# A change to a kernel

A Trainium2 kernel in raw Bass. Each change is traced through the code before it is run; then its result is given, and at the end why.

## The inputs

From the reference program:

~~~python
kernel_name = 'mk_seq_preln_d1_jaxref_r8_d914cf'
_drawn_inputs = setup_inputs
def setup_inputs(seed: int=0):
    np.random.seed(seed)
    _w = jnp.asarray
    def _L0_attn_setup():
        import jax, jax.numpy as jnp
        import numpy as np
        N_HEADS = 16
        HEAD_DIM = 64
        DIM = 128
        BATCH = 2
        SEQ = 256
        key = jax.random.key(seed)
        ks = jax.random.split(key, 6)
        hd = N_HEADS * HEAD_DIM
        scale_in = 1.0 / np.sqrt(DIM)
        scale_out = 1.0 / np.sqrt(hd)
        return {'x': jax.random.normal(ks[0], (BATCH, SEQ, DIM), dtype=jnp.float32), 'Wq': jax.random.normal(ks[1], (DIM, hd), dtype=jnp.float32) * scale_in, 'Wk': jax.random.normal(ks[2], (DIM, hd), dtype=jnp.float32) * scale_in, 'Wv': jax.random.normal(ks[3], (DIM, hd), dtype=jnp.float32) * scale_in, 'Wo': jax.random.normal(ks[4], (hd, DIM), dtype=jnp.float32) * scale_out, 'bo': jnp.zeros((DIM,), dtype=jnp.float32)}
    _L0_attn_in = _L0_attn_setup()
    def _L0_ffn_setup():
        import jax, jax.numpy as jnp
        import numpy as np
        NUM_EXPERTS = 160
        TOP_K = 8
        ROUTED_SCALE = 2.5
        HIDDEN = 128
        INTER = 64
        key = jax.random.key(seed)
        ks = jax.random.split(key, 7)
        B, S = (1, 256)
        return {'hidden_states': jax.random.normal(ks[0], (B, S, HIDDEN), dtype=jnp.float32), 'router_w': jax.random.normal(ks[1], (NUM_EXPERTS, HIDDEN), dtype=jnp.float32) * 0.02, 'expert_bias': jnp.zeros((NUM_EXPERTS,), dtype=jnp.float32), 'w_gate': jax.random.normal(ks[2], (NUM_EXPERTS, INTER, HIDDEN), dtype=jnp.float32) * 0.02, 'w_down': jax.random.normal(ks[3], (NUM_EXPERTS, HIDDEN, INTER), dtype=jnp.float32) * 0.02, 'w_gate_shared': jax.random.normal(ks[4], (INTER, HIDDEN), dtype=jnp.float32) * 0.02, 'w_down_shared': jax.random.normal(ks[5], (HIDDEN, INTER), dtype=jnp.float32) * 0.02}
    _L0_ffn_in = _L0_ffn_setup()
    _d = {'L0_attn_x': _L0_attn_in['x'], 'L0_attn_Wq': _L0_attn_in['Wq'], 'L0_attn_Wk': _L0_attn_in['Wk'], 'L0_attn_Wv': _L0_attn_in['Wv'], 'L0_attn_Wo': _L0_attn_in['Wo'], 'L0_attn_bo': _L0_attn_in['bo'], 'L0_ffn_router_w': _L0_ffn_in['router_w'], 'L0_ffn_expert_bias': _L0_ffn_in['expert_bias'], 'L0_ffn_w_gate': _L0_ffn_in['w_gate'], 'L0_ffn_w_down': _L0_ffn_in['w_down'], 'L0_ffn_w_gate_shared': _L0_ffn_in['w_gate_shared'], 'L0_ffn_w_down_shared': _L0_ffn_in['w_down_shared']}
    _x0 = _d['L0_attn_x']
    _d['L0_attn_x'] = jax.random.normal(jax.random.fold_in(jax.random.key(seed), 1), (16, 256, 128), dtype=_x0.dtype)
    del _x0
    return _d
def setup_inputs(seed=0):
    import zlib
    import numpy as np
    out = dict(_drawn_inputs(seed))
    spreads = {'L0_attn_bo': (0.0, 0.1), 'L0_ffn_expert_bias': (0.0, 0.578)}
    factors = {'L0_ffn_router_w': 3.685,
     'L0_ffn_w_gate': 3.522,
     'L0_ffn_w_down': 3.508,
     'L0_ffn_w_gate_shared': 3.117,
     'L0_ffn_w_down_shared': 3.07}
    for name, (base, spread) in spreads.items():
        noise = np.random.default_rng([zlib.crc32(name.encode()), seed]).standard_normal(out[name].shape)
        drawn = base * np.exp(spread * noise) if base else spread * noise
        out[name] = jnp.asarray(drawn.astype(out[name].dtype))
    for name, factor in factors.items():
        out[name] = (out[name] * factor).astype(out[name].dtype)
    return out
~~~

## The kernel

This version passes the check below. Parts that the changes do not touch are left out, as marked.

~~~python
import concourse.bass as bass
from concourse import mybir
from contextlib import ExitStack
F32 = mybir.dt.float32
F32R = mybir.dt.float32r
BF16 = mybir.dt.bfloat16
I32 = mybir.dt.int32
U32 = mybir.dt.uint32
ALU = mybir.AluOpType
ACT = mybir.ActivationFunctionType
AX = mybir.AxisListType
P = 128
B, SEQ, D = 16, 256, 128
H, DH = 16, 64
G = H // 2
T = B * SEQ
NT = T // P
TB = SEQ // P
E, INTER, TOPK = 160, 64, 8
ROUTED_SCALE = 2.5
EPS = 1e-5
NSTEP = B * G
HB = 64
NBLK = T * TOPK // HB + 2 * E
GB = 8
RW = GB * HB // P
RING = 4
YR = 4
W_EARLY, W_LATE = 5, 4
ACT_EARLY, ACT_LATE = 7, 28
E_LATE = 20
SEQ_BLK = SEQ * TOPK // HB
SEALED = B - 2
FRESH = E + SEALED * SEQ_BLK
COMBINE_FROM = 10
STORE_LAG = 6
PACE, PACE_HEAD, PACE_FROM = 3, 27, 33
NGRP = NBLK // GB
CLEAR = NBLK * HB // 1024
CLEAR_A = 22
BC = -(-NBLK // P)
TURNS = NGRP // RING
assert NGRP % RING == 0 and (TURNS - COMBINE_FROM) % YR == 0 and NT % YR == 0
assert (E + 2 * SEQ_BLK) * HB <= CLEAR_A * 1024 and CLEAR % 2 == 0 and CLEAR_A % 2 == 0
TILES_BY = [3 * j // 2 for j in range(TURNS - COMBINE_FROM + 1)]
assert RING * COMBINE_FROM >= (E + SEQ_BLK) // GB + RING and TURNS - COMBINE_FROM == B and TILES_BY[-1] % YR == 0
LEAD, LATE_RANKS, LATE_TABLE = 4, 4, 33
TILES = [0, 2, 1, 3, 4, 6, 5, 7]
SCAT = [2, 2, 2, 2, 2, 2, 2, 2]
SCAT_G = 1
W_FIRST = 2 * P
WIN = 3
MARK = 2.0 ** 22
HALF_UP = 0.5 - 0.5 / HB
WIN_LATE = FRESH // P
TABLE_A = 3
assert sum(SCAT) == TB * TOPK and FRESH % (RING * GB) == 0
assert NBLK == FRESH + E + 2 * SEQ_BLK and WIN_LATE + WIN >= BC and TABLE_A <= WIN_LATE
def build(nc, x, wq, wk, wv, wo, bo, rwT, ebias, wgd, wgsT, wdsT, out):
    slot_x = nc.dram_tensor("slot_x", [NBLK * HB, D], F32).ap()
    block_y = nc.dram_tensor("block_y", [NBLK * HB, D], F32).ap()
    ffn_xT = nc.dram_tensor("ffn_xT", [B * D, SEQ], F32).ap()
    with ExitStack() as ctx:
        def sb(name, shape, dt=F32, at=ctx):
            return at.enter_context(nc.sbuf_tensor(name, shape, dt))
        def sem(name):
            return ctx.enter_context(nc.semaphore(name))
        def wait(eng, s, value):
            if not isinstance(value, int) or value > 0:
                eng.wait_ge(s, value)
        def copied_by_dve(n):
            if not isinstance(n, int):
                return W_LATE
            if n < 2:
                return 0
            return W_EARLY if n < ACT_EARLY else GB if n < ACT_LATE else W_LATE
        def act_copies(n):
            if not isinstance(n, int):
                return n - (ACT_LATE - ACT_EARLY)
            return min(n, ACT_EARLY) if n < ACT_LATE else n - (ACT_LATE - ACT_EARLY)
        held = {}
        def wait_apart(eng, s, value):
            if isinstance(value, int):
                wait(eng, s, value)
            else:
                eng.reg_mov(held[eng], value)
                eng.wait_ge(consts, 5)
                eng.wait_ge(s, held[eng])
# ... lines 89 to 98 left out
        xn2_src = sb("xn2_src", [P, TB, D])
        slot_u = sb("slot_u", [P, 2, TB, TOPK], U32)
        actx = ExitStack()
        with actx:
            def sa(name, shape, dt=F32):
                return sb(name, shape, dt, actx)
            rw_sb = sa("rw_sb", [D, E])
            eb_sb = sa("eb_sb", [P, TB, E])
            ones_row = sa("ones_row", [P, E])
            room = sa("room", [P, E])
            last_blk = sa("last_blk", [P, E])
            nb_new = sa("nb_new", [P, E])
            first_new = sa("first_new", [P, E])
            shift = sa("shift", [P, E])
            xn2T = sa("xn2T", [D, SEQ])
            z_sb = sa("z_sb", [P, TB, E])
            repl = sa("repl", [P, TB, E])
            moved = repl
            newest = sa("newest", [P, E])
            mask = sa("mask", [P, TB, E], BF16)
            n_taken = sa("n_taken", [P, 1])
            st2 = sa("st2", [P, TB, 6])
            mv2 = sa("mv2", [P, TB, 2])
            ve2 = sa("ve2", [P, TB])
# ... lines 123 to 130 left out
            blk_num_i = sa("blk_num_i", [P, BC], I32)
            blk_w = sa("blk_w", [P, WIN])
            old_w = sa("old_w", [P, WIN])
            found = sa("found", [P, WIN])
            free = sa("free", [P, WIN])
            fix = sa("fix", [P, WIN])
            top_s = sa("top_s", [P, TB, TOPK])
            top_w = sa("top_w", [P, TB, TOPK])
            top_i = sa("top_i", [P, TB, TOPK], U32)
            slot8 = sa("slot8", [P, TB, TOPK])
            e_of = sa("e_of", [P, TB, TOPK], U32)
            eq = sa("eq", [P, TB, TOPK, TOPK])
            eqw = sa("eqw", [P, TB, TOPK, TOPK])
            w_e = sa("w_e", [P, TB, TOPK])
            wsum = sa("wsum", [P, TB])
            wsc = sa("wsc", [P, TB])
            winv = sa("winv", [P, TB])
            row_a = sa("row_a", [P, TB, TOPK], U32)
            row_b = sa("row_b", [P, TB, TOPK], U32)
# ... lines 150 to 178 left out
        yg = sb("yg", [P, YR, TOPK, D])
# ... lines 180 to 182 left out
        y_b = sb("y_b", [P, 2, RW, D])
# ... lines 184 to 189 left out
        def bank(name, n=1, c=ctx):
            return c.enter_context(nc.psum_tensor(name, [P, n, 512], F32))
        psS = bank("psS", 2)
        psT = bank("psT", 2)
        psY = bank("psY")
        psVM = bank("psVM")
        psO = bank("psO")
        psA = bank("psA")
# ... lines 198 to 202 left out
                xb_ok x1_ok ln2_st ln2_ag ln2_ve ln2_rs ln2_xn x2t_ps x2t_ok x2_st xs_in seal_ok lg_ps z_ok ez_ok den_ok
                pr_ok top_ok rep_ok mask_ok rk_ps d_ok s8_ok su_ok xs_ok eo_ok ti_ok eq_ok eqw_ok
                wc_ok wi_ok wn_ok we_ok wr_ok scat scat_l
                b_ps b_dve b_pool tab_ok new_ok scan_ok fn_ok sh_ok mv_ok dq_ok pl_ok nw_ok st_ok bw_ok ow_ok le_ok fr_ok fx_ok
                be_ok pa_ok pb_ok pab_ok pcd_ok pc_ok pd_ok po_ok
                w_cp wa_cp xt2_ps xt2_ok g_ps h_ok y_ps y_ok
                sh_ps hs_ok sho_ps shared_ok yw_ok y4_ok y2_ok ys_ok yr_ok acc_ok""".split():
            s[name] = sem(name)
        ld = [sem(f"load{i}") for i in range(RING)]
        sty = [sem(f"store_y{i}") for i in range(2)]
        gat = [sem(f"gather{i}") for i in range(YR)]
        gat_last = sem("gather_last")
        sto = [sem(f"store_out{i}") for i in range(YR)]
        def experts_of(eng, n, first=0, count=GB):
            _, chosen = nc.values_load_multi_w_load_instructions(
                blk_i[0:1, bass.ds(n * GB + first, count)], [eng.engine], min_val=0, max_val=E - 1,
                skip_runtime_bounds_check_because="the table holds min(expert, E - 1) of experts from 0")
            return chosen
        def live(b, g, lag, last=NSTEP):
            return not isinstance(b, int) or 0 <= G * b + g - lag < last
        def seq(b, lag):
            return not isinstance(b, int) or 0 <= b - lag < B
        def is_last(b, lag):
            return isinstance(b, int) and b - lag == B - 1
        def sequences(eng, body):
            body(0)
            body(1)
            body(2)
            body(3)
            with eng.Fori(4, B) as b:
                body(b)
            body(B)
            body(B + 1)
            body(B + 2)
        def heads(m, k):
            return m[:, k // 2 * 8 + k % 2:k // 2 * 8 + 8:2, :]
        def probs_transposed(eng, copy, h, g, u):
            wait(eng, s["t_ps"], 2 * u + h + 1)
            wait(eng, s["o_ps"], u - 1)
            copy(pT_sb[:, (g - 3) % 2, h].rearrange("p a t -> p (a t)"), psT[:, h, :]).then_inc(s[f"pt{h}_ok"], 1)
        block = ctx.enter_context(nc.Block())
        @block.sync
        def _(sp):
# ... lines 246 to 262 left out
            def cleared(rows, c, n):
                v = rows.rearrange("(c p k) d -> p c (k d)", p=P, k=8)
                return v[:, bass.ds(c, n), :], zero[:, :].unsqueeze(1).broadcast_to([P, n, 8 * D])
# ... lines 266 to 281 left out
            for i in range(E_LATE // 10):
                sp.dma_start(w_all[:, 10 * i:10 * i + 10], wgd[:, 10 * i:10 * i + 10]).then_inc(s["we_in"], 16)
            sp.wait_ge(s["scat"], 16 * SEALED * TB * TOPK)
            xv = slot_x.rearrange("(n p k) d -> n p (k d)", p=P, k=RW)
            yv = block_y.rearrange("(n p k) d -> n p (k d)", p=P, k=RW)
            def load_group(it, r, first):
                n = RING * it + r
                if not first:
                    sp.wait_ge(s["xt2_ps"], n - RING + 1)
                sp.dma_start(xb[:, r].rearrange("p k d -> p (k d)"),
                             xv[bass.ds(n, 1)].rearrange("o p f -> (o p) f")).then_inc(ld[r], 16)
            def store_y(n, par):
                sp.wait_ge(s["y_ok"], n + 1)
                sp.dma_start(yv[bass.ds(n, 1)].rearrange("o p f -> (o p) f"),
                             y_b[:, par].rearrange("p k d -> p (k d)")).then_inc(sty[par], 16)
            def turn(it, chunk=None):
                for r in range(RING):
                    load_group(it, r, False)
                    store_y(RING * it + (r - STORE_LAG), (r - STORE_LAG) % 2)
                if chunk is not None:
                    wait(sp, s["sh_ps"], chunk)
                    sp.dma_start(xs, xT[chunk]).then_inc(s["xs_in"], 16)
            xT = ffn_xT.rearrange("(b p) t -> b p t", p=D)
            ov = out.rearrange("b s d -> (b s) d").rearrange("(n p) d -> n p d", p=P)
            def store_out(n, r):
                sp.wait_ge(s["acc_ok"], n + 1)
                sp.dma_start(ov[bass.ds(n, 1)].rearrange("o p d -> (o p) d"), acc[:, r, :]).then_inc(sto[r], 16)
            for r in range(RING):
                load_group(0, r, True)
            for r in range(RING):
                load_group(1, r, False)
                if RING + r >= STORE_LAG:
                    store_y(RING + r - STORE_LAG, (r - STORE_LAG) % 2)
            with sp.Fori(2, COMBINE_FROM - 2) as it:
                turn(it)
            sp.wait_ge(s["scat_l"], 16 * (NT - SEALED * TB) * TOPK)
            sp.wait_ge(s["x2_st"], 16 * B)
            for c in range(2):
                turn(COMBINE_FROM - 2 + c, c)
            for j in range(TURNS - COMBINE_FROM):
                turn(COMBINE_FROM + j, j + 2 if j + 2 < B else None)
                for n in range(TILES_BY[max(j - 1, 0)], TILES_BY[j]):
                    store_out(n, n % YR)
            for n in range(NGRP - STORE_LAG, NGRP):
                store_y(n, n % 2)
            for n in range(TILES_BY[-2], TILES_BY[-1]):
                store_out(n, n % YR)
            with sp.Fori(TILES_BY[-1] // YR, NT // YR) as q:
                for k in range(YR):
                    store_out(YR * q + k, k)
            for par in range(2):
                sp.wait_ge(sty[par], 8 * NGRP)
            for r in range(YR):
                sp.wait_ge(sto[r], 16 * (NT // YR))
        @block.tensor
        def _(pe):
            def split_product(dst, wsl, xsl, last):
                for n, (a, c) in enumerate(((0, 0), (0, 1), (1, 0))):
                    m = pe.matmul(dst, wsl[a], xsl[c], start=(n == 0), stop=(n == 2))
                if last is not None:
                    m.then_inc(last, 1)
            def scores(par):
                for qt in range(TB):
                    for h in range(2):
                        r = slice(h * DH, (h + 1) * DH)
                        m = pe.matmul(psS[:, h, qt * SEQ:(qt + 1) * SEQ], qk_sb[r, par, 0, qt * P:(qt + 1) * P],
                                      qk_sb[r, par, 1, :], start=True, stop=True)
                        if qt == TB - 1:
                            m.then_inc(s["s_ps"], 1)
            def body(b, steps=G):
                for g in range(steps):
# ... lines 353 to 365 left out
                    if live(b, g, 3):
                        u = step - 3
                        for h in range(2):
                            wait(pe, s["pn_ok"], 2 * u + 1 + h)
                            wait(pe, s["pna_ok" if h else "pnd_ok"], u + 1)
                            wait(pe, s[f"pt{h}_ok"], u)
                            for qt in range(TB):
# ... lines 373 to 393 left out
                    if g == 1 and isinstance(b, int) and b == B:
                        pe.wait_ge(s["be_ok"], SEALED)
                        pe.wait_ge(s["qk_ok"], NSTEP)
                        table(psY[:, 0, :], 0, TABLE_A)
# ... lines 398 to 439 left out
            def values_read(b, n):
                wait(pe, s["v_ok"], min(G // 2 * b + n, G // 2 * B) if isinstance(b, int) else G // 2 * b + n)
            def ffn_transposes(b):
                wait(pe, s["ln2_xn"], TB * b)
                for i in range(TB):
                    m = pe.transpose(psVM[:, 0, i * P:(i + 1) * P], xn2[:, i, :], ident[:])
                m.then_inc(s["x2t_ps"], 1)
            def logits(b):
                wait(pe, s["x2t_ok"], b)
                for i in range(TB):
                    m = pe.matmul(psVM[:, 0, i * E:(i + 1) * E], xn2T[:, i * P:(i + 1) * P], rw_sb[:],
                                  start=True, stop=True)
                m.then_inc(s["lg_ps"], 1)
            def ranks(ps):
                for i in range(TB):
                    o = ps[:, i * E:(i + 1) * E]
                    m = pe.matmul(o, tri[:], mask[:, i, :], start=True, stop=(i == 0))
                    for j in range(i):
                        m = pe.matmul(o, ones_bf[:], mask[:, j, :], start=False, stop=(j == i - 1))
                o = ps[:, TB * E:(TB + 1) * E]
                for j in range(TB):
                    m = pe.matmul(o, ones_bf[:], mask[:, j, :], start=(j == 0), stop=(j == TB - 1))
                m.then_inc(s["rk_ps"], 1)
            def table(ps, c0, c1):
                for c in range(c0, c1):
                    n = min(P, NBLK - c * P)
                    m = pe.matmul(ps[:, (c - c0) * P:(c - c0) * P + n], blk_e[:, c:c + 1].broadcast_to([P, P]), ident[:, 0:n],
                                  start=True, stop=True)
                m.then_inc(s["b_ps"], 1)
            def input_transpose(b):
                wait(pe, s["ln1_xn"], TB * (b + 1))
                for i in range(TB):
                    m = pe.transpose(psO[:, 0, SEQ + i * P:SEQ + (i + 1) * P], xn1[:, i, :], ident[:])
                m.then_inc(s["xt_ps"], 1)
# ... lines 474 to 483 left out
            def shared_hidden(n):
                pe.wait_ge(s["xs_in"], 16 * (n + 1))
                pe.matmul(psT[0:INTER, 1, 0:SEQ], wgs_sb[:], xs, start=True, stop=True).then_inc(s["sh_ps"], 1)
            def shared_out(n):
                for i in range(TB):
                    m = pe.matmul(psT[:, 0, i * P:(i + 1) * P], hs[:, i * P:(i + 1) * P], wds_sb[:], start=True, stop=True)
                m.then_inc(s["sho_ps"], 1)
            hidden = h_b[:].rearrange("p a k t -> p a (k t)")
            def hidden_place(i):
                c = i % 2 + 2 * (i // 4)
                return slice(i // 2 % 2 * INTER, (i // 2 % 2 + 1) * INTER), slice(c * HB, (c + 1) * HB)
            def transposes(it, r, n):
                par = r % 2
                pe.wait_ge(ld[r], 16 * (it + 1))
                wait(pe, s["xt2_ok"], n - 1)
                for i in range(RW):
                    m = pe.transpose(psT[:, par, i * P:(i + 1) * P], xb[:, r, i, :], ident[:])
                m.then_inc(s["xt2_ps"], 1)
            def gates(r, n, share=True):
                par = r % 2
                pe.wait_ge(s["xt2_ok"], n + 1)
                wait(pe, s["w_cp"], n - 1)
                if share and copied_by_dve(n) < GB:
                    pe.wait_ge(s["wa_cp"], act_copies(n) + 1)
                wait(pe, s["h_ok"], n - 1)
                for i in TILES:
                    half, cols = hidden_place(i)
                    m = pe.matmul(psS[half, par, cols], w_b[:, RING - 1 - r, i, 0:INTER],
                                  xbT[:, par, :, i * P // GB:(i + 1) * P // GB], start=True, stop=True)
                m.then_inc(s["g_ps"], 1)
            def downs(r, n):
                par = r % 2
                ps = ((psY, psVM), (psO, psA))[par]
                wait_apart(pe, s["y_ok"], n - 1)
                wait_apart(pe, s["h_ok"], n + 1)
                for i in TILES:
                    half, cols = hidden_place(i)
                    m = pe.matmul(ps[i // 2 % 2][i % 2 * HB:(i % 2 + 1) * HB, 0, i // 4 * D:(i // 4 + 1) * D],
                                  hidden[half, par, cols], w_b[half, RING - 1 - r, i, INTER:], start=True, stop=True)
                m.then_inc(s["y_ps"], 1)
            def experts(it, chunk=None, share=True):
                for r in range(RING):
                    n = RING * it + r
                    early = n if isinstance(n, int) else None
                    if r == 1 and chunk is not None:
                        pe.wait_ge(s["hs_ok"], chunk + 1)
                    if r == 2 and chunk is not None:
                        pe.wait_ge(s["shared_ok"], chunk + 1)
                    if early == LATE_RANKS + 1:
                        pe.wait_ge(s["d_ok"], B)
                    if early == LATE_TABLE + 1:
                        pe.wait_ge(s["tab_ok"], 2)
                    transposes(it, r, n)
                    if early == 0:
                        continue
                    if early == 1:
                        pe.wait_ge(s["p_ok"], 4 * NSTEP)
                    gates((r - 1) % RING, n - 1, share)
                    if early == 1:
                        ffn_transposes(B)
                        logits(B)
                    if early == LATE_RANKS:
                        pe.wait_ge(s["mask_ok"], B)
                        ranks(psT[:, (r - 1) % 2, :])
                    if early == LATE_TABLE:
                        pe.wait_ge(s["be_ok"], B)
                        table(psT[:, (r - 1) % 2, :], TABLE_A, BC)
                    if r == 0 and chunk is not None:
                        shared_hidden(chunk)
                    if r == 1 and chunk is not None:
                        shared_out(chunk)
                    if early == 1:
                        continue
                    if early == 2:
                        pe.wait_ge(s["z_ok"], B)
                        pe.wait_ge(s["tab_ok"], 1)
                    if early == 3:
                        pe.wait_ge(s["ot_ok"], NSTEP)
                        pe.wait_ge(s["x1_ok"], B)
                    downs((r - 2) % RING, n - 2)
# ... lines 564 to 579 left out
        def _(act):
            def rounded(c, name):
                act.wait_ge(s[f"wq_{name}"], 16)
                act.activation(wq_hi[:, c], wq_sb[:, c], ACT.Copy, scale=DH ** -0.5).then_inc(s["w_hi_ok"], 1)
                act.wait_ge(s[f"wk_{name}"], 16)
                act.copy(wk_hi[:, c], wk_sb[:, c]).then_inc(s["w_hi_ok"], 1)
                act.wait_ge(s[f"wv_{name}"], 16)
                act.copy(wv_hi[:, c], wv_sb[:, c]).then_inc(s["w_hi_ok"], 1)
            rounded(slice(0, W_FIRST), "in")
            rounded(slice(W_FIRST, H * DH), "rest")
            def body(b, steps=G):
                for g in range(steps):
                    step = G * b + g
                    if live(b, g, 0):
                        wait(act, s["yq_ps"], step + 1)
                        wait(act, s["s_ps"], 2 * (step - 1))
                        act.copy(qk_sb[:, g % 2].rearrange("p a t -> p (a t)"), psY[:, 0, :]).then_inc(s["qk_ok"], 1)
                    if live(b, g, 3):
                        for h in range(2):
                            probs_transposed(act, act.copy, h, g, step - 3)
                    if g % 2 == 1 and live(b, g, 0):
                        wait(act, s["v_ps"], G // 2 * b + g // 2 + 1)
                        wait(act, s["o_ps"], step - 3)
                        act.copy(v_sb[:, g // 2 % 2].rearrange("p t a d -> p (t a d)"), psVM[:, 0, :]).then_inc(s["v_ok"], 1)
                    if g == 4 and seq(b, 1):
                        ffn_input(b)
# ... lines 606 to 624 left out
            def ffn_input(b):
                wait(act, s["x2t_ps"], b)
                wait(act, s["lg_ps"], b - 1)
                wait(act, s["x2_st"], 16 * (b - 1))
                act.copy(xn2T[:], psVM[:, 0, 0:SEQ]).then_inc(s["x2t_ok"], 1)
            def keep_input(b):
                wait(act, s["x2t_ok"], b)
                act.dma_start(ffn_xT.rearrange("(b p) t -> b p t", p=D)[bass.ds(b - 1, 1)].rearrange("o p t -> (o p) t"),
                              xn2T[:]).then_inc(s["x2_st"], 16)
            def exponentials(b):
                wait(act, s["z_ok"], b)
                act.activation(z_sb[:], z_sb[:], ACT.Exp, scale=-1.0).then_inc(s["ez_ok"], 1)
# ... lines 637 to 641 left out
            def shared(n):
                act.wait_ge(s["sh_ps"], n + 1)
                wait(act, s["sho_ps"], n)
                act.activation(hs, psT[0:INTER, 1, 0:SEQ], ACT.Silu).then_inc(s["hs_ok"], 1)
            def evac(r, n):
                par = r % 2
                act.wait_ge(s["xt2_ps"], n + 1)
                wait(act, s["g_ps"], n - 1)
                act.copy(xbT[:, par].rearrange("p a t -> p (a t)"), psT[:, par, :]).then_inc(s["xt2_ok"], 1)
            def silu(r, n):
                par = r % 2
                act.wait_ge(s["g_ps"], n + 1)
                wait(act, s["y_ps"], n - 1)
                act.activation(h_b[:, par].rearrange("p k t -> p (k t)"), psS[:, par, 0:GB // 2 * HB],
                               ACT.Silu).then_inc(s["h_ok"], 1)
            def outputs(r, n, first):
                par = r % 2
                act.wait_ge(s["y_ps"], n + 1)
                if not first:
                    act.wait_ge(sty[par], 8 * (n - par))
                for k in range(2):
                    m = act.copy(y_b[:, par, k::2, :], ((psY, psVM), (psO, psA))[par][k][:, 0, 0:RW // 2 * D].rearrange("p (a d) -> p a d", d=D))
                m.then_inc(s["y_ok"], 1)
            def weights_of(r, n):
                first = copied_by_dve(n)
                for i, e in enumerate(experts_of(act, n, first, GB - first), first):
                    m = act.copy(w_b[:, RING - 1 - r, i, :], w_all[:, bass.ds(e, 1), :].rearrange("p o i -> p (o i)"))
                m.then_inc(s["wa_cp"], 1)
            def experts(it, chunk=None, share=True):
                for r in range(RING):
                    n = RING * it + r
                    early = n if isinstance(n, int) else None
                    if early == 0:
                        act.wait_ge(s["tab_ok"], 1)
                        act.wait_ge(s["we_in"], 16 * (E // 10))
                        weights_of(0, 0)
                    evac(r, n)
                    if early == 0:
                        weights_of(1, 1)
                        continue
                    if early == 1:
                        ffn_input(B)
                        keep_input(B)
                        weights_of(2, 2)
                        exponentials(B)
                    silu((r - 1) % RING, n - 1)
                    if r == 0 and chunk is not None:
                        shared(chunk)
                    if early == 1:
                        weights_of(3, 3)
                        continue
                    outputs((r - 2) % RING, n - 2, early in (2, 3))
                    if share and (early is None or early + 2 < NGRP and copied_by_dve(early + 2) < GB):
                        weights_of((r + 2) % RING, n + 2)
            for it in range(LEAD):
                experts(it)
            with act.Fori(LEAD, ACT_LATE // RING - 1) as it:
                experts(it, share=False)
            experts(ACT_LATE // RING - 1)
            with act.Fori(ACT_LATE // RING, COMBINE_FROM - 1) as it:
                experts(it)
            act.wait_ge(s["tab_ok"], 2)
            experts(COMBINE_FROM - 1, 0)
            with act.Fori(COMBINE_FROM, TURNS - 1) as it:
                experts(it, it - (COMBINE_FROM - 1))
            experts(TURNS - 1)
            silu(RING - 1, NGRP - 1)
            for k in (2, 1):
                outputs(RING - k, NGRP - k, False)
        @block.gpsimd
        def _(pool):
            held[pool] = pool.alloc_register("pool_wait")
            pool.memset(ident[:], 0.0).then_inc(s["b_pool"], 1)
            pool.wait_ge(s["b_pool"], 1)
            pool.affine_select(out=ident[:], in_=ident[:], compare_op=ALU.not_equal, fill=1.0, base=0,
                               pattern=[[-1, P]], channel_multiplier=1).then_inc(consts, 1)
            pool.memset(half[:], -0.5).then_inc(consts, 1)
            pool.memset(zero[:], 0.0).then_inc(consts, 1)
# ... lines 720 to 722 left out
            def inverse_deviation(b, which, mv, ve, rs):
                wait_apart(pool, s[which + "_ag"], b + 1)
                pool.tensor_scalar(ve[:], mv[:, :, 1], EPS, 1.0, ALU.add, ALU.mult).then_inc(s[which + "_ve"], 1)
                wait(pool, s[which + "_ve"], b + 1)
                pool.tensor_tensor(rs[:], ve[:], half[:], ALU.pow).then_inc(s[which + "_rs"], 1)
            inverse_deviation(0, "ln1", mv1, ve1, rs1)
            pool.memset(tri[:], 0.0).then_inc(s["b_pool"], 1)
            pool.memset(room[:], -HALF_UP).then_inc(s["b_pool"], 1)
            for t in (last_blk, n_taken):
                pool.memset(t[:], 0.0).then_inc(s["b_pool"], 1)
# ... lines 733 to 766 left out
            def scatter(b, g):
                k = (g - SCAT_G) % G
                lag = 2 if g >= SCAT_G else 3
                if k < len(SCAT) and seq(b, lag):
                    last = is_last(b, lag)
                    if k == 0:
                        wait_apart(pool, s["su_ok"], b - 1)
                        if not last:
                            wait_apart(pool, s["xs_ok"], b - 1)
# ... lines 776 to 780 left out
                    for n in range(k0, k0 + SCAT[k]):
                        i, j = n // TOPK, n % TOPK
                        pool.indirect_dma_start(slot_x, bass.IndirectOffsetOnAxis(ap=slot_u[:, int(last), i, j:j + 1], axis=0),
                                                (xn2 if last else xn2_src)[:, i, :], None).then_inc(s["scat_l" if late else "scat"], 16)
            sequences(pool, body)
            pool.wait_ge(s["po_ok"], SEALED)
            pool.wait_ge(s["x2_st"], 16 * B)
            pool.wait_ge(s["scat"], 16 * SEALED * TB * TOPK)
            pool.wait_ge(s["scat_l"], 16 * (NT - SEALED * TB) * TOPK)
            def gather(n):
                r, b = n % YR, n // TB
                wait(pool, s["ys_ok"], n - YR + 1)
                if n == 2:
                    pool.wait_ge(s["wr_ok"], B)
                    pool.wait_ge(s["po_ok"], B)
                if n % TB == 0:
                    for k in range(2):
                        pool.wait_ge(sty[k], 8 * NGRP if b >= SEALED else 8 * SEQ_BLK // GB * b + 8 * (E + SEQ_BLK) // GB)
                for k in range(TOPK):
                    i = TOPK * n + k
                    if i % PACE == 0:
                        pool.wait_ge(s["xt2_ps"], min(PACE_HEAD + i // 2, PACE_FROM + i // PACE, NGRP))
                    pool.indirect_dma_start(yg[:, r, k, :], None, block_y,
                                            bass.IndirectOffsetOnAxis(ap=pos_u[:, n, k:k + 1], axis=0)
                                            ).then_inc(gat_last if n == NT - 1 and k == TOPK - 1 else gat[r], 16)
            for n in range(NT):
                gather(n)
        @block.vector
        def _(dve):
            def ln_stats(b, which, st, mv):
                if which == "ln2":
                    wait_apart(dve, s["x1_ok"], b + 1)
                for i in range(TB):
                    src = x_res[:, bass.ds(b * TB + i, 1), :].rearrange("p o d -> p (o d)")
                    m = dve.bn_stats(st[:, i, :], src)
                m.then_inc(s[which + "_st"], 1)
                wait_apart(dve, s[which + "_st"], b + 1)
                for i in range(TB):
                    m = dve.bn_aggr(mv[:, i, :], st[:, i, :])
                m.then_inc(s[which + "_ag"], 1)
            def ln_apply(b, which, dst, mv, rs):
                wait(dve, s[which + "_rs"], b + 1)
                for i in range(TB):
                    src = x_res[:, bass.ds(b * TB + i, 1), :].rearrange("p o d -> p (o d)")
                    dve.tensor_scalar(dst[:, i, :], src, mv[:, i, 0:1], rs[:, i:i + 1], ALU.subtract,
                                      ALU.mult).then_inc(s[which + "_xn"], 1)
            def input_kept(b):
                wait(dve, s["xt_ps"], b + 1)
                dve.tensor_copy(xn1[:].rearrange("p i d -> p (i d)"), psO[:, 0, SEQ:2 * SEQ]).then_inc(s["xt_st"], 1)
            def input_split(b, turned):
                wait(dve, s["v_ps"], G // 2 * b)
                wait(dve, s["yq_ps"], G * b)
                dve.tensor_copy(xnT_hi[:], turned).then_inc(s["xt_hi"], 1)
                wait(dve, s["xt_hi"], b + 1)
                dve.tensor_tensor(xnT_lo[:], turned, xnT_hi[:].bitcast(F32), ALU.subtract).then_inc(s["xt_lo"], 1)
# ... lines 836 to 838 left out
            def rest_q(c, n):
                dve.wait_ge(s["w_hi_ok"], n)
                dve.scalar_tensor_tensor(out=wq_lo[:, c], in0=wq_sb[:, c], scalar=DH ** -0.5, in1=wq_hi[:, c].bitcast(F32),
                                         op0=ALU.mult, op1=ALU.subtract).then_inc(s["w_lo_ok"], 1)
            def rest_of(lo, w, hi, c, n):
                dve.wait_ge(s["w_hi_ok"], n)
                dve.tensor_tensor(lo[:, c], w[:, c], hi[:, c].bitcast(F32), ALU.subtract).then_inc(s["w_lo_ok"], 1)
# ... lines 846 to 859 left out
            def biased(b):
                wait(dve, s["lg_ps"], b)
                wait(dve, s["den_ok"], b - 1)
                dve.tensor_tensor(z_sb[:], psVM[:, 0, 0:TB * E].rearrange("p (i e) -> p i e", i=TB), eb_sb[:],
                                  ALU.add).then_inc(s["z_ok"], 1)
            def best(b):
                n = b
                wait(dve, s["ez_ok"], n)
                wait(dve, s["ti_ok"], n - 1)
                dve.tensor_scalar(score[:], z_sb[:], -1.0, -1.0, ALU.mult, ALU.add).then_inc(s["den_ok"], 1)
                wait_apart(dve, s["den_ok"], n)
                for i in range(TB):
                    m = dve.max(top_s[:, i, :], score[:, i, :])
                m.then_inc(s["top_ok"], 1)
            def choose(b):
                n = b
                wait_apart(dve, s["top_ok"], n)
                for i in range(TB):
                    m = dve.match_replace(repl[:, i, :], top_s[:, i, :], score[:, i, :], 0.0)
                m.then_inc(s["rep_ok"], 1)
                wait(dve, s["rep_ok"], n)
                wait(dve, s["rk_ps"], n - 1)
                dve.tensor_tensor(mask[:], score[:], repl[:], ALU.not_equal).then_inc(s["mask_ok"], 1)
            def row(t, n):
                return t[:].unsqueeze(1).broadcast_to([P, n, E])
            def seal():
                dve.wait_ge(s["st_ok"], 3 * SEALED)
                dve.tensor_scalar(room[:], ones_row[:], -HALF_UP, None, ALU.mult).then_inc(s["seal_ok"], 1)
                dve.tensor_scalar(n_taken[:], ones_row[:, 0:1], float(FRESH), None, ALU.mult).then_inc(s["seal_ok"], 1)
            def distances(b, ps):
                n = b - 1
                wait(dve, s["rk_ps"], n)
                wait(dve, s["st_ok"], 3 * (n - 1))
                if isinstance(b, int) and b == SEALED + 2:
                    dve.wait_ge(s["seal_ok"], 2)
                dve.scalar_tensor_tensor(out=d[:], in0=ps[:, 0:(TB + 1) * E].rearrange("p (i e) -> p i e", i=TB + 1),
                                         scalar=1.0 / HB, in1=row(room, TB + 1), op0=ALU.mult,
                                         op1=ALU.subtract).then_inc(s["d_ok"], 1)
            def blocks_taken(b):
                return newest if is_last(b, 2) else taken
            def new_blocks(b):
                n = b - 1
                taken = blocks_taken(b)
                wait(dve, s["d_ok"], n)
                dve.tensor_scalar(nb_new[:], d[:, TB, :], 1.5 * 2.0 ** 23, -1.5 * 2.0 ** 23, ALU.add, ALU.add).then_inc(s["new_ok"], 1)
                dve.tensor_tensor(placed[:], d[:, 0:TB, :], row(last_blk, TB), ALU.add).then_inc(s["dq_ok"], 1)
                wait(dve, s["new_ok"], n)
                dve.tensor_tensor_scan(taken[:], ones_row[:], nb_new[:], n_taken[:, 0:1], ALU.mult, ALU.add).then_inc(s["scan_ok"], 1)
                wait(dve, s["scan_ok"], n)
                dve.tensor_tensor(first_new[:], taken[:], nb_new[:], ALU.subtract).then_inc(s["fn_ok"], 1)
            def slot_numbers(b):
                n = b - 1
                wait(dve, s["fn_ok"], n)
                dve.tensor_tensor(shift[:], first_new[:], last_blk[:], ALU.subtract).then_inc(s["sh_ok"], 1)
                wait(dve, s["sh_ok"], n)
                dve.scalar_tensor_tensor(out=moved[:], in0=d[:, 0:TB, :], scalar=MARK / HB + HALF_UP, in1=row(shift, TB),
                                         op0=ALU.is_ge, op1=ALU.mult).then_inc(s["mv_ok"], 1)
                if not is_last(b, 2):
                    dve.tensor_tensor(room[:], nb_new[:], d[:, TB, :], ALU.subtract).then_inc(s["st_ok"], 1)
                wait(dve, s["mv_ok"], n)
                wait(dve, s["dq_ok"], n)
                dve.tensor_tensor(placed[:], placed[:], moved[:], ALU.add).then_inc(s["pl_ok"], 1)
            def best_slots(b):
                n = b - 1
                wait_apart(dve, s["pl_ok"], n)
                for i in range(TB):
                    m = dve.max(slot8[:, i, :], placed[:, i, :])
                m.then_inc(s["s8_ok"], 1)
                wait(dve, s["s8_ok"], n)
                if not is_last(b, 2):
                    wait(dve, s["scat"], 16 * TB * TOPK * (b - 2))
                dve.tensor_scalar(slot_u[:, int(is_last(b, 2))], slot8[:], -(MARK / HB + HALF_UP), float(HB), ALU.add, ALU.mult).then_inc(s["su_ok"], 1)
            def new_state(b):
                n = b - 1
                dve.scalar_tensor_tensor(out=newest[:], in0=nb_new[:], scalar=0.5, in1=taken[:], op0=ALU.is_gt,
                                         op1=ALU.mult).then_inc(s["nw_ok"], 1)
                wait(dve, s["nw_ok"], n)
                dve.tensor_tensor(last_blk[:], last_blk[:], newest[:], ALU.max).then_inc(s["st_ok"], 1)
                dve.tensor_copy(n_taken[:], taken[:, E - 1:E]).then_inc(s["st_ok"], 1)
            def chosen(b):
                n = b - 1
                for i in range(TB):
                    m = dve.max_index(e_of[:, i, :], slot8[:, i, :], placed[:, i, :])
                m.then_inc(s["eo_ok"], 1)
# ... lines 944 to 960 left out
            def best_places(b):
                for i in range(TB):
                    m = dve.max_index(top_i[:, i, :], top_s[:, i, :], score[:, i, :])
                m.then_inc(s["ti_ok"], 1)
# ... lines 965 to 969 left out
                dve.tensor_copy(blk_w[:], blk_num[:, first]).then_inc(s["bw_ok"], 1)
# ... lines 971 to 985 left out
            def inverses(b):
                dve.reciprocal(top_w[:], top_s[:]).then_inc(s["pr_ok"], 1)
# ... lines 988 to 1008 left out
            def table(ps, c0, c1):
                cols = slice(c0 * P, min(c1 * P, NBLK))
                dve.tensor_scalar(blk_i[:, cols], ps[:, 0:cols.stop - cols.start], float(E - 1), None,
                                  ALU.min).then_inc(s["tab_ok"], 1)
            def ffn_norm(b):
                wait(dve, s["x2t_ps"], b - 1)
                wait(dve, s["xs_ok"], b - 1)
                ln_apply(b - 1, "ln2", xn2, mv2, rs2)
# ... lines 1017 to 1102 left out
            def shared(n):
                dve.wait_ge(s["sho_ps"], n + 1)
                xr = x_res[:, bass.ds(TB * n, TB), :]
                dve.tensor_tensor(xr, psT[:, 0, 0:SEQ].rearrange("p (i d) -> p i d", i=TB), xr, ALU.add).then_inc(s["shared_ok"], 1)
            def weights_of(r, n, first, share=True):
                chosen_experts = experts_of(dve, n, 0, copied_by_dve(n) if share else GB)
                if not first:
                    dve.wait_ge(s["y_ps"], n - RING + 1)
                for i, e in enumerate(chosen_experts):
                    m = dve.tensor_copy(w_b[:, RING - 1 - r, i, :], w_all[:, bass.ds(e, 1), :].rearrange("p o i -> p (o i)"))
                m.then_inc(s["w_cp"], 1)
# ... lines 1114 to 1146 left out
            def turn(it, chunk=None, share=True):
                for r in range(RING):
                    weights_of(r, RING * it + r, False, share)
                    if r == 2 and chunk is not None:
                        shared(chunk)
            def group(n):
                weights_of(n % RING, n, n < RING)
# ... lines 1154 to 1205 left out
_OUTS = [((B, SEQ, D), "float32")]
def kernel(**inputs):
# ... lines 1208 to 1212 left out
    given = {
        "x": pre["x"], "Wq": pre["Wq"], "Wk": pre["Wk"], "Wv": pre["Wv"], "Wo": pre["Wo"], "bo": pre["bo"],
        "rwT": pre["router_w"].T, "ebias": pre["expert_bias"],
        "wgd": _np.concatenate([pre["w_gate"].transpose(2, 0, 1),
                                _np.tile(pre["w_down"].transpose(2, 0, 1), (2, 1, 1))], axis=2),
# ... lines 1218 to 1221 left out
    for name, a in given.items():
        a = _np.ascontiguousarray(a)
        arrays[f"in_{name}_dram"] = a
        args.append(nc.dram_tensor(f"in_{name}_dram", a.shape, _mybir.dt.from_np(a.dtype), kind="ExternalInput").ap())
    for i, (shape, dtype) in enumerate(_OUTS):
        dt = _mybir.dt.from_np(_np.dtype(dtype))
        args.append(nc.dram_tensor(f"out_{i}_dram", shape, dt, kind="ExternalOutput").ap())
# ... lines 1229 to 1232 left out
~~~

## The check

Each version is built for the chip and then run in the instruction-level simulator with its race detector on. The run must end, and the outputs must be finite and agree with the reference within bounds. A version can fail by a data race, a semaphore race, a deadlock, NaN or inf, wrong values, a read of memory that it has not written, or a refusal by the build. The simulator fills memory that was never written with NaN and refuses most reads of bytes that still belong to an earlier tile.

## Change 1, to the kernel above

~~~diff
--- before.py
+++ after.py
@@ -34,6 +34,7 @@
 FRESH = E + SEALED * SEQ_BLK
 COMBINE_FROM = 10
 STORE_LAG = 6
+WIDE_FROM, WIDE_TO = 2 * RING, (E + SEQ_BLK) // GB + RING
 PACE, PACE_HEAD, PACE_FROM = 3, 27, 33
 NGRP = NBLK // GB
 CLEAR = NBLK * HB // 1024
@@ -105,12 +106,6 @@
             rw_sb = sa("rw_sb", [D, E])
             eb_sb = sa("eb_sb", [P, TB, E])
             ones_row = sa("ones_row", [P, E])
-            room = sa("room", [P, E])
-            last_blk = sa("last_blk", [P, E])
-            nb_new = sa("nb_new", [P, E])
-            first_new = sa("first_new", [P, E])
-            shift = sa("shift", [P, E])
-            xn2T = sa("xn2T", [D, SEQ])
             z_sb = sa("z_sb", [P, TB, E])
             repl = sa("repl", [P, TB, E])
             moved = repl
@@ -137,6 +132,12 @@
             top_s = sa("top_s", [P, TB, TOPK])
             top_w = sa("top_w", [P, TB, TOPK])
             top_i = sa("top_i", [P, TB, TOPK], U32)
+            room = sa("room", [P, E])
+            last_blk = sa("last_blk", [P, E])
+            nb_new = sa("nb_new", [P, E])
+            first_new = sa("first_new", [P, E])
+            shift = sa("shift", [P, E])
+            xn2T = sa("xn2T", [D, SEQ])
             slot8 = sa("slot8", [P, TB, TOPK])
             e_of = sa("e_of", [P, TB, TOPK], U32)
             eq = sa("eq", [P, TB, TOPK, TOPK])
@@ -209,7 +210,7 @@
                 sh_ps hs_ok sho_ps shared_ok yw_ok y4_ok y2_ok ys_ok yr_ok acc_ok""".split():
             s[name] = sem(name)
         ld = [sem(f"load{i}") for i in range(RING)]
-        sty = [sem(f"store_y{i}") for i in range(2)]
+        sty = [sem(f"store_y{i}") for i in range(RING)]
         gat = [sem(f"gather{i}") for i in range(YR)]
         gat_last = sem("gather_last")
         sto = [sem(f"store_out{i}") for i in range(YR)]
@@ -218,6 +219,12 @@
                 blk_i[0:1, bass.ds(n * GB + first, count)], [eng.engine], min_val=0, max_val=E - 1,
                 skip_runtime_bounds_check_because="the table holds min(expert, E - 1) of experts from 0")
             return chosen
+        def is_wide(n):
+            return WIDE_FROM <= n < WIDE_TO
+        def y_at(r, wide):
+            if wide and r >= 2:
+                return yg[:, YR - 1, (r - 2) * RW:(r - 1) * RW, :]
+            return y_b[:, r % 2]
         def live(b, g, lag, last=NSTEP):
             return not isinstance(b, int) or 0 <= G * b + g - lag < last
         def seq(b, lag):
@@ -290,14 +297,15 @@
                     sp.wait_ge(s["xt2_ps"], n - RING + 1)
                 sp.dma_start(xb[:, r].rearrange("p k d -> p (k d)"),
                              xv[bass.ds(n, 1)].rearrange("o p f -> (o p) f")).then_inc(ld[r], 16)
-            def store_y(n, par):
+            def store_y(n, r, wide):
                 sp.wait_ge(s["y_ok"], n + 1)
                 sp.dma_start(yv[bass.ds(n, 1)].rearrange("o p f -> (o p) f"),
-                             y_b[:, par].rearrange("p k d -> p (k d)")).then_inc(sty[par], 16)
-            def turn(it, chunk=None):
+                             y_at(r, wide).rearrange("p k d -> p (k d)")).then_inc(sty[r], 16)
+            def turn(it, chunk=None, wide=False):
                 for r in range(RING):
                     load_group(it, r, False)
-                    store_y(RING * it + (r - STORE_LAG), (r - STORE_LAG) % 2)
+                    n = RING * it + (r - STORE_LAG)
+                    store_y(n, (r - STORE_LAG) % RING, is_wide(n) if isinstance(n, int) else wide)
                 if chunk is not None:
                     wait(sp, s["sh_ps"], chunk)
                     sp.dma_start(xs, xT[chunk]).then_inc(s["xs_in"], 16)
@@ -311,9 +319,11 @@
             for r in range(RING):
                 load_group(1, r, False)
                 if RING + r >= STORE_LAG:
-                    store_y(RING + r - STORE_LAG, (r - STORE_LAG) % 2)
-            with sp.Fori(2, COMBINE_FROM - 2) as it:
+                    store_y(RING + r - STORE_LAG, (r - STORE_LAG) % RING, False)
+            for it in range(2, LEAD):
                 turn(it)
+            with sp.Fori(LEAD, COMBINE_FROM - 2) as it:
+                turn(it, wide=True)
             sp.wait_ge(s["scat_l"], 16 * (NT - SEALED * TB) * TOPK)
             sp.wait_ge(s["x2_st"], 16 * B)
             for c in range(2):
@@ -323,14 +333,14 @@
                 for n in range(TILES_BY[max(j - 1, 0)], TILES_BY[j]):
                     store_out(n, n % YR)
             for n in range(NGRP - STORE_LAG, NGRP):
-                store_y(n, n % 2)
+                store_y(n, n % RING, False)
             for n in range(TILES_BY[-2], TILES_BY[-1]):
                 store_out(n, n % YR)
             with sp.Fori(TILES_BY[-1] // YR, NT // YR) as q:
                 for k in range(YR):
                     store_out(YR * q + k, k)
-            for par in range(2):
-                sp.wait_ge(sty[par], 8 * NGRP)
+            for k in range(RING):
+                sp.wait_ge(sty[k], 16 * NGRP // RING)
             for r in range(YR):
                 sp.wait_ge(sto[r], 16 * (NT // YR))
         @block.tensor
@@ -654,20 +664,32 @@
                 wait(act, s["y_ps"], n - 1)
                 act.activation(h_b[:, par].rearrange("p k t -> p (k t)"), psS[:, par, 0:GB // 2 * HB],
                                ACT.Silu).then_inc(s["h_ok"], 1)
-            def outputs(r, n, first):
+            def stored(r, n, back):
+                c = (r - back) % RING
+                act.wait_ge(sty[c], 16 // RING * (n - back - c) + 16)
+            def outputs(r, n, wide=False):
                 par = r % 2
                 act.wait_ge(s["y_ps"], n + 1)
-                if not first:
-                    act.wait_ge(sty[par], 8 * (n - par))
+                if not isinstance(n, int):
+                    stored(r, n, RING if wide else 2)
+                elif 2 <= n < WIDE_FROM + 2 or n >= WIDE_TO + 2:
+                    stored(r, n, 2)
+                elif n >= WIDE_FROM + RING:
+                    stored(r, n, RING)
+                elif n >= WIDE_FROM + 2:
+                    act.wait_ge(s["su_ok"], B)
+                    act.wait_ge(s["lg_ps"], B)
+                    act.wait_ge(s["x2_st"], 16 * B)
+                y = y_at(r, is_wide(n) if isinstance(n, int) else wide)
                 for k in range(2):
-                    m = act.copy(y_b[:, par, k::2, :], ((psY, psVM), (psO, psA))[par][k][:, 0, 0:RW // 2 * D].rearrange("p (a d) -> p a d", d=D))
+                    m = act.copy(y[:, k::2, :], ((psY, psVM), (psO, psA))[par][k][:, 0, 0:RW // 2 * D].rearrange("p (a d) -> p a d", d=D))
                 m.then_inc(s["y_ok"], 1)
             def weights_of(r, n):
                 first = copied_by_dve(n)
                 for i, e in enumerate(experts_of(act, n, first, GB - first), first):
                     m = act.copy(w_b[:, RING - 1 - r, i, :], w_all[:, bass.ds(e, 1), :].rearrange("p o i -> p (o i)"))
                 m.then_inc(s["wa_cp"], 1)
-            def experts(it, chunk=None, share=True):
+            def experts(it, chunk=None, share=True, wide=False):
                 for r in range(RING):
                     n = RING * it + r
                     early = n if isinstance(n, int) else None
@@ -690,15 +712,14 @@
                     if early == 1:
                         weights_of(3, 3)
                         continue
-                    outputs((r - 2) % RING, n - 2, early in (2, 3))
+                    outputs((r - 2) % RING, n - 2, wide)
                     if share and (early is None or early + 2 < NGRP and copied_by_dve(early + 2) < GB):
                         weights_of((r + 2) % RING, n + 2)
             for it in range(LEAD):
                 experts(it)
             with act.Fori(LEAD, ACT_LATE // RING - 1) as it:
-                experts(it, share=False)
-            experts(ACT_LATE // RING - 1)
-            with act.Fori(ACT_LATE // RING, COMBINE_FROM - 1) as it:
+                experts(it, share=False, wide=True)
+            for it in range(ACT_LATE // RING - 1, COMBINE_FROM - 1):
                 experts(it)
             act.wait_ge(s["tab_ok"], 2)
             experts(COMBINE_FROM - 1, 0)
@@ -707,7 +728,7 @@
             experts(TURNS - 1)
             silu(RING - 1, NGRP - 1)
             for k in (2, 1):
-                outputs(RING - k, NGRP - k, False)
+                outputs(RING - k, NGRP - k)
         @block.gpsimd
         def _(pool):
             held[pool] = pool.alloc_register("pool_wait")
@@ -794,8 +815,8 @@
                     pool.wait_ge(s["wr_ok"], B)
                     pool.wait_ge(s["po_ok"], B)
                 if n % TB == 0:
-                    for k in range(2):
-                        pool.wait_ge(sty[k], 8 * NGRP if b >= SEALED else 8 * SEQ_BLK // GB * b + 8 * (E + SEQ_BLK) // GB)
+                    for k in range(RING):
+                        pool.wait_ge(sty[k], 16 // RING * (NGRP if b >= SEALED else (E + SEQ_BLK * (b + 1)) // GB))
                 for k in range(TOPK):
                     i = TOPK * n + k
                     if i % PACE == 0:
~~~

### Trace

1. The diff, hunk by hunk.
 - New constants `WIDE_FROM, WIDE_TO` = 8 and (160+32)//8+4 = 28.
 - `room`, `last_blk`, `nb_new`, `first_new`, `shift` and `xn2T` (5·640 + 1024 = 4224 bytes per partition) move behind `top_i`.
 - `sty` goes from 2 to 4 semaphores. `is_wide` and `y_at` are new; `y_at` gives `yg[:, 3, 0:4]` or `yg[:, 3, 4:8]` to residues 2 and 3.
 - `store_y` and the sync turns take a residue and a width; turns 2 and 3 are unrolled; the tail waits cover four semaphores.
 - `outputs` gets new waits (`stored`, `su_ok`, `lg_ps`, `x2_st`) and a new destination. Scalar turns 6 to 8 become static.
 - The gather waits on `sty` are rescaled.

2. Constants. NBLK = 832, NGRP = 104, TURNS = 26, RW = 4, SEQ_BLK = 32, SEALED = 14, LEAD = 4. Wide groups are 8..27. Those stored from `yg` are 10, 11, 14, 15, 18, 19, 22, 23, 26 and 27.

3. Do store and copy name the same buffer? On sync, turns 2 and 3 store n = 2..9, statically. The loop for turns 4..7 stores 10..25 with `wide=True`, all wide. Turn 8 is static and stores 26..29, with `is_wide` true for 26 and 27 only. On scalar, turns 0..3 reach n = 13 statically. The loop for turns 4 and 5 covers n = 14..21 with `wide=True`. Turn 6, static, covers 22..25, and turn 7 covers 26..29. The residue in sync is (r-6)%4 and in scalar (r-2)%4, both n%4. The buffers agree on every trip.

4. Does `stored` give the right value? With c = (r-back)%4 = (n-back)%4, the value is 4·(n-back-c)+16. For n = 9, back 2: c = 3, 4·4+16 = 32, the second store on `sty[3]`, group 7. For n = 12, back 4: c = 0, 4·8+16 = 48, group 8. For n = 21: c = 1, 4·16+16 = 80, group 17. For n = 32: c = 2, 4·28+16 = 128, group 30. The arithmetic is right.

5. Does each copy wait for the last user of its own buffer? Groups 10 and 11 are the first users of `yg`. Group 12 reuses `y_b[:, 0]` from group 8, and the wait is on 8. Groups 28 and 29 take the `elif n >= WIDE_FROM + RING` branch (n < 30) and wait for 24 and 25, the last users of `y_b`. Group 30 waits for 28. Buffer reuse inside the scalar engine is covered.

6. Legality. `y_at(...)` is [P, 4, 128], contiguous per partition, so `rearrange("p k d -> p (k d)")` and `y[:, k::2, :]` hold. The source stays in PSUM and is read by scalar; the destination is fp32 SBUF. Nothing for the build to refuse.

7. Does the wait for `su_ok`, `lg_ps`, `x2_st` at group 10 hang? `x2_st` comes from `keep_input(B)`, issued by scalar at group 1, and `lg_ps` from tensor at its group 1. If `outputs(10)` waits, y_ok stays at 10. Tensor can still finish `downs(11)`, so y_ps can reach 12 and vector's `weights_of` can reach group 15 before blocking. Whether vector issues `best_slots(B + 1)` by then lies partly in omitted lines; no cycle is printed.

8. Old contents of `yg` slot 3 (bytes 12288..16383 of `yg`). The moved arrays appear meant to lie there, and their last uses match the three new waits: `room` to `shift` end before `su_ok`, and `xn2T` is read by `logits(B)` and `keep_input(B)`. The offsets contain omitted allocations, so the exact fit cannot be closed. The move also lowers `z_sb`, `repl`, `newest`, `mask` by 4224 bytes. If `yg` starts where `rw_sb` does, `newest` moves from byte 9344 (slot 2, behind `po_ok` and `wr_ok` at `n == 2`) to 5120 (slot 1, written by `gather(1)` with no such wait). Whether later readers of `newest` are already ordered depends on omitted vector lines. It stays an open risk.

9. Are the four store semaphores each used by one store at a time? Before the change, `outputs(n)` waited for store n-2 on the same semaphore, so store n was issued only after store n-2 was complete. Now the previous store on the semaphore is n-4.
 - Entering: store 10 follows store 6 on `sty[2]`. `outputs(8)` has waited for 6, so they are ordered; likewise 7 and 11.
 - Middle: `outputs(14)` waits for `sty[2]` ≥ 4·(10-2)+16 = 48, group 10. Ordered.
 - Narrow part: `outputs(36)` follows `outputs(34)`, which waited for 32. Ordered.

10. Leaving: store 30 follows store 26 on `sty[2]`. `outputs(28)` waits on `sty[0]` for 24, `outputs(29)` on `sty[1]` for 25, `outputs(30)` on `sty[0]` for 28 and `outputs(31)` on `sty[1]` for 29. The first scalar wait on `sty[2]` after group 26 is `outputs(32)`, ≥ 128. Sync issues store 30 after `sp.wait_ge(s["y_ok"], 31)` and its load waits on `xt2_ps`, none of which is a wait for store 26 on `sty[2]` itself. So no scalar wait on `sty[2]` stands between 26 and 30, and none on `sty[3]` between 27 and 31.

11. Does any wait sit at the value between them? `gather(2)` has b = 1 and waits `16 // RING * ((160 + 64) // 8)` = 4·28 = 112 on each semaphore. That is exactly the seventh store, group 26 on `sty[2]` and group 27 on `sty[3]`. Increments of store 30 could count toward 112 early only if store 30 were in flight together with store 26. The Trainium skill's DMA page says that the engines finish independently, that completion is not FIFO per issuing engine, and that two DMAs in flight sharing a semaphore can satisfy the earlier one's wait early. Both stores being on sync's queue therefore gives no order by itself.

12. Does another wait of the gather hide this? Pacing at i = 15 asks `xt2_ps` ≥ 34, which concerns transposes, not stores. `po_ok` and `wr_ok` concern routing. The pool waits at 96 for `gather(0)` concern stores 20..23; the next stores 24..27 come after `outputs(24..27)` waited for exactly those, so 96 is sound. For 112 on `sty[2]` and `sty[3]` no wait for exactly those stores exists. The consequence of a wait met early would be real as well: `gather(3)` writes `yg` slot 3, the source of stores 26 and 27, and gathers of sequence 1 may read their rows in `block_y`.

13. Remaining places. Final waits are 16·104/4 = 416, 26 stores per semaphore, a full total. For b ≥ 2 the gather asks 4·32 = 128, the eighth store, 28..31. `outputs(32..35)` wait for 30..33 by back 2, so store 34 follows 30 and store 32 follows 28. Sound. Only the exit from the wide range lacks a scalar wait on the same semaphore before its next store.

14. Weighing. Indexing, buffer choice and the ordinary reuse waits close. The reordering of the routing buffers leaves a possible race that the omitted lines decide. The printed lines do show a wait at 112 on `sty[2]` and `sty[3]` that increments of different stores could meet if nothing orders those stores. The forecast is a semaphore race, with a pass possible if the checker does not distinguish stores of one queue.

Verdict before the run: it fails with a semaphore race (chance of passing: 27 in 100).

### Result

The version failed with a data race.

~~~text
RaceCondition: Single-core race (core 0)
READ(newest) without proper synchronization with prior op WRITE(yg) that updates gather1 to 48, but this READ only waited on gather1 >= 0. The prior op is SDMA packets on SWDGE queue 0 (qPoolDynamic) engines 0,1,2,3,4,5,6,7,8,9,10,11,12,13,14,15 (#266 on engine 0).
Prior Instruction I-6919 :  PL DMACopy out=[dt.float32@yg_set+1280:[[4096, 128], [1, 128]]] in=[dt.float32@block_y_set:[[128, 53248], [1, 128]], dt.uint32@pos_u_set+10:[[256, 128], [1, 1]], R[Pool_last_index_6917]] queue=qPoolDynamic mode=Copy oob_is_err=True cce_op=AluOpType.bypass single_packet=False ant_dge_precooked=False  update:S[gather1]+=16
Current Instruction I-10586 : DVE TensorScalarPtr wait:S[bw_ok]>=16 out=[dt.float32@d_set:[[480, 128], [1, 160]], dt.float32@found_set:[[3, 128], [1, 1]]] in=[dt.float32@newest_set:[[160, 128], [1, 160]], dt.float32@blk_w_set:[[3, 128], [1, 1]]] op0=AluOpType.is_le reverse0=False op1=AluOpType.add reverse1=False apply_transpose=False is_tensor_scalar_addr=False is_scalar_tensor_tensor=False is_tensor_tensor_scan=False negate_second_output=False 
~~~

## Trying a fix

Step 8 names it: `gather(1)`'s write at `yg_set+1280` (byte 5120) meets moved `newest`, still read by I-10586 after `bw_ok` 16. The `po_ok`/`wr_ok` waits must precede tile 1, covering its moved neighbours too. Steps 10 and 11's stores 30 and 31 also get a direct wait.

~~~diff
--- before.py
+++ after.py
@@ -675,4 +675,6 @@
                 elif 2 <= n < WIDE_FROM + 2 or n >= WIDE_TO + 2:
                     stored(r, n, 2)
+                    if WIDE_TO + 2 <= n < WIDE_TO + RING:
+                        stored(r, n, RING)
                 elif n >= WIDE_FROM + RING:
                     stored(r, n, RING)
@@ -812,5 +814,5 @@
                 r, b = n % YR, n // TB
                 wait(pool, s["ys_ok"], n - YR + 1)
-                if n == 2:
+                if n == 1:
                     pool.wait_ge(s["wr_ok"], B)
                     pool.wait_ge(s["po_ok"], B)
~~~

Tile 1 now starts after routing ends, the guard that slots 2 and 3 already had. `outputs(30)` and `outputs(31)` wait for 112 on `sty[2]` and `sty[3]`, so stores 30 and 31 follow 26 and 27. The left-out vector lines must raise `po_ok` and `wr_ok` before they need tile 1, which is likely; otherwise a deadlock follows. A late use of another moved buffer in slot 0 or 3 is the remaining risk. A pass is the likelier end. Chance of passing: 80 in 100.

The patched version passed the check.

The pass confirms that holding tile 1 back until `wr_ok` and `po_ok` reach B orders the gather after the reported read; the patched version was not run on a chip. The fault is cured at the price of overlap between tile 1's gathers and the end of routing. No run tested the waits in `outputs(30)` and `outputs(31)` alone. The forecast's view of the vector order was a guess at left-out lines.

## Why change 1 failed

The rule is that two accesses to the same bytes, at least one of them a write, need an order between them, here between a gather DMA and a vector read; it comes from the message. Before the change `newest` lay in slot 2, so the waits at `n == 2` stood ahead of the first gather over it. Afterwards none of the printed waits ahead of that gather counted the comparison: `po_ok` is asked only up to `SEALED`, and pacing at i = 9 asks `xt2_ps` ≥ 31, while tensor asks `be_ok` ≥ B at group 33. On a chip gathered rows could replace `newest` before it is compared.

The trace in hindsight. Step 8 computed the right move and left it as "an open risk"; step 14 ranked it below the semaphore. Three printed facts would have raised it: `blocks_taken` returns `newest` for the last sequence, tensor's `be_ok` ≥ B wait for the late table stands at `early == LATE_TABLE` (33), and the first pacing wait in `gather(1)` asks for 31. The `n == 2` guard also marks which slots the old layout protected.

Steps 10 to 12 pass over the wait of `outputs(30)` for store 28, a store of the same shape that sync issued behind store 26 on the same queue: by the DMA page of the Trainium skill an increment lands only after every earlier write of its SDMA engine, and the message does not report a fault there. The first run stopped at the data race, and the patched version changed both places at once.

Two smaller slips change nothing in the outcome. Step 1 says that scalar turns 6 to 8 become static, but turn 6 already was (`experts(ACT_LATE // RING - 1)`), so only turns 7 and 8 do. Step 13 gives 128 for every b ≥ 2, but that is the value for b = 2 only: it rises by 16 per sequence up to b = 13, and from b = `SEALED` it is 416.

To carry over. When allocations are reordered in a region that a later buffer reuses, recompute the offset of every array that shifts, not only those moved. Then check that each one's last access, read or write, is ordered before the first write to the slot it now lies under.
